# A change to a kernel

A Trainium2 kernel in Tile. Each change is traced through the code before it is run; then its result is given, and at the end why.

## The inputs

The reference program's inputs, by name, type and shape:

~~~text
x: float32 [4, 256, 256]
ctx_2048: float32 [4, 64, 256]
itok_BxS_0_1023: int32 [4, 256]
L0_xattn_ln_w: float32 [256]
L0_xattn_ln_b: float32 [256]
L0_xattn_wq: float32 [2048, 256]
L0_xattn_wq_scale: float32 []
L0_xattn_q_in_scale: float32 [256]
L0_xattn_wqx: float32 [2048, 256]
L0_xattn_wqx_scale: float32 []
L0_xattn_qx_in_scale: float32 [256]
L0_xattn_wk: float32 [1024, 256]
L0_xattn_wk_scale: float32 []
L0_xattn_k_in_scale: float32 [256]
L0_xattn_wv: float32 [1024, 256]
L0_xattn_wv_scale: float32 []
L0_xattn_v_in_scale: float32 [256]
L0_xattn_w_kv_x: float32 [2048, 256]
L0_xattn_qln_w: float32 [128]
L0_xattn_qln_b: float32 [128]
L0_xattn_kln_w: float32 [128]
L0_xattn_kln_b: float32 [128]
L0_xattn_qxln_w: float32 [128]
L0_xattn_qxln_b: float32 [128]
L0_xattn_kxln_w: float32 [128]
L0_xattn_kxln_b: float32 [128]
L0_xattn_wproj: float32 [256, 4096]
L0_xattn_proj_w_scale: float32 []
L0_xattn_proj_in_scale: float32 []
L0_xattn_proj_smooth: float32 [4096]
L0_ffn_gate_weight: float32 [32, 256]
L0_ffn_gate_up_proj: float32 [32, 192, 256]
L0_ffn_down_proj: float32 [32, 256, 96]
L0_ffn_similarity: float32 [32, 32]
L1_xattn_W_kvc: float32 [256, 64]
L1_xattn_W_dq: float32 [256, 96]
L1_xattn_W_uq: float32 [96, 2048]
L1_xattn_W_qr: float32 [96, 1024]
L1_xattn_W_uk: float32 [64, 2048]
L1_xattn_W_kr: float32 [64, 64]
L1_xattn_W_uv: float32 [64, 2048]
L1_xattn_W_o: float32 [2048, 256]
L1_ffn_wq_gate: int32 [704, 256]
L1_ffn_s_gate: float32 [704]
L1_ffn_wq_up: int32 [704, 256]
L1_ffn_s_up: float32 [704]
L1_ffn_wq_down: int32 [256, 704]
L1_ffn_s_down: float32 [256]
~~~

## The kernel

This version passes the check below. Parts that the changes do not touch are left out, as marked.

~~~python
import math
from contextlib import ExitStack
import concourse.bass as bass
from concourse import mybir
from concourse.masks import make_identity
F32 = mybir.dt.float32
F32R = mybir.dt.float32r
BF16 = mybir.dt.bfloat16
U16 = mybir.dt.uint16
U32 = mybir.dt.uint32
I32 = mybir.dt.int32
AF = mybir.ActivationFunctionType
# ... lines 13 to 15 left out
P = 128
B, S, H = 4, 256, 256
SC = 64
NT = B * S // P
KC = H // P
EPS = 1e-5
NH, D = 16, 128
# ... lines 23 to 27 left out
KVC, QC, R = 64, 96, 64
# ... lines 29 to 32 left out
COLS = {}
_at = 0
for _name, _n in (
    ("ln_w", 2), ("ln_b", 2), ("in_scale", 8),
    ("qln_w", 1), ("qln_b", 1), ("kln_w", 1), ("kln_b", 1),
    ("qxln_w", 1), ("qxln_b", 1), ("kxln_w", 1), ("kxln_b", 1),
    ("smooth", 32), ("s_gate", HC), ("s_up", HC),
    ("ws", 4), ("proj_in", 1), ("proj_w", 1),
):
    COLS[_name] = (_at, _n)
    _at += _n
NCOL = _at
def build(tc, ctx, t, out):
    nc = tc.nc
    const = ctx.enter_context(tc.tile_pool(name="const", bufs=1))
    small = ctx.enter_context(tc.tile_pool(name="small", bufs=3))
    ln = ctx.enter_context(tc.tile_pool(name="ln", bufs=2))
    psum = ctx.enter_context(tc.tile_pool(name="psum", bufs=8, space=PSUM))
    def bank(name):
        return psum.tile([P, 512], F32, tag="bank", name=name)
    xs = const.tile([P, NT, H], F32, name="xs")
    for n in range(NT):
        nc.sync.dma_start(xs[:, n, :], t["x"][n * P : (n + 1) * P, :])
    cols = const.tile([P, NCOL], F32, name="cols")
    nc.sync.dma_start(cols[:], t["cols"])
    ctxT = const.tile([P, KC, B * SC], F32, name="ctxT")
    nc.sync.dma_start(ctxT[:], t["ctxT"].rearrange("(k p) n -> p k n", p=P))
    def col(name, i=0, rows=P):
        at = COLS[name][0] + i
        return cols[:rows, at : at + 1]
    ident = const.tile([P, P], F32, name="ident")
    make_identity(nc, ident[:])
    mhalf = const.tile([P, 16], F32, name="mhalf")
    nc.gpsimd.memset(mhalf[:], -0.5)
# ... lines 67 to 72 left out
    def rstd_of(dst, var, name):
        n = var.shape[-1]
        ve = small.tile([P, n], F32, tag="ve", name=f"ve_{name}")
        nc.vector.tensor_scalar(ve[:], var, EPS, None, ALU.add)
        nc.gpsimd.tensor_tensor(dst, ve[:], mhalf[:, :n], ALU.pow)
    def layer_norm(dst, src, name):
        st = small.tile([P, 6], F32, tag="ln_st", name=f"ln_st_{name}")
        nc.vector.bn_stats(st[:], src)
        mv = small.tile([P, 2], F32, tag="ln_mv", name=f"ln_mv_{name}")
        nc.vector.bn_aggr(mv[:], st[:])
        rs = small.tile([P, 1], F32, tag="ln_rs", name=f"ln_rs_{name}")
        rstd_of(rs[:], mv[:, 1:2], name)
        nc.vector.tensor_scalar(dst, src, mv[:, 0:1], rs[:], ALU.subtract, ALU.mult)
    def transposed_rows(dst, name):
        for m in range(NT // 2):
            ps = bank(f"ps_{name}_{m}")
            psv = ps[:].rearrange("p (n k s) -> p n k s", n=2, k=KC)
            for i in range(2):
                n = 2 * m + i
                xn = ln.tile([P, H], F32, tag="xn", name=f"xn_{name}_{n}")
                layer_norm(xn[:], xs[:, n, :], f"{name}_{n}")
                for k in range(KC):
                    nc.tensor.transpose(psv[:, i, k, :], xn[:, k * P : (k + 1) * P], ident[:])
            dv = dst[:, :, 2 * m * P : (2 * m + 2) * P].rearrange("p k (n s) -> p n k s", n=2)
            for i in range(2):
                if i == 0:
                    nc.vector.tensor_copy(dv[:, i], psv[:, i])
                else:
                    nc.scalar.copy(dv[:, i], psv[:, i])
    def fp8_round(pool, dst, yb, shape, name):
        nc.vector.tensor_scalar(yb, yb, FP8_MAX, -FP8_MAX, ALU.min, ALU.max)
        cb = pool.tile([P, *shape], BF16, tag="fp8_c", bufs=2, name=f"fp8_c_{name}")
        nc.vector.tensor_scalar(cb[:].bitcast(U16), yb.bitcast(U16), 0x7F80, None, ALU.bitwise_and)
        nc.vector.tensor_scalar(cb[:], cb[:], 2.0**-6, 1.5 * 2.0**4, ALU.max, ALU.mult)
        nc.vector.tensor_tensor(yb, yb, cb[:], ALU.add)
        nc.gpsimd.tensor_tensor(dst, yb, cb[:], ALU.subtract)
    def softmax_rows(dst, src, scale, name):
        mx = small.tile([P, 8], F32, tag="sr_mx", name=f"sr_mx_{name}")
        nc.vector.tensor_reduce(mx[:], src, AX.X, ALU.max)
        nc.vector.tensor_tensor(dst, src, mx[:].unsqueeze(2).to_broadcast([P, 8, SC]), ALU.subtract)
        nc.scalar.activation(dst, dst, AF.Exp, scale=scale)
        sm = small.tile([P, 8], F32, tag="sr_sm", name=f"sr_sm_{name}")
        nc.vector.tensor_reduce(sm[:], dst, AX.X, ALU.add)
        nc.vector.reciprocal(sm[:], sm[:])
        nc.gpsimd.tensor_tensor(dst, dst, sm[:].unsqueeze(2).to_broadcast([P, 8, SC]), ALU.mult)
    with ExitStack() as l0:
        one = l0.enter_context(tc.tile_pool(name="l0one", bufs=1))
        wraw = l0.enter_context(tc.tile_pool(name="l0raw", bufs=2))
        wpool = l0.enter_context(tc.tile_pool(name="l0w", bufs=1))
        unit = l0.enter_context(tc.tile_pool(name="l0unit", bufs=2))
        stage = l0.enter_context(tc.tile_pool(name="l0stage", bufs=3))
        quant = l0.enter_context(tc.tile_pool(name="l0quant", bufs=2))
        prob = l0.enter_context(tc.tile_pool(name="l0prob", bufs=2))
# ... lines 126 to 131 stand in the diff
            cols[:, COLS["in_scale"][0] : COLS["in_scale"][0] + 8].rearrange("p (j k) -> p j k", k=KC),
            cols[:, COLS["ws"][0] : COLS["ws"][0] + 4].unsqueeze(2).to_broadcast([P, 4, KC]),
            ALU.mult,
        )
        r_sm = one.tile([P, 32], F32, name="r_sm")
        nc.vector.reciprocal(r_sm[:], cols[:, COLS["smooth"][0] : COLS["smooth"][0] + 32])
        pscale = one.tile([P, 1], F32, name="pscale")
        nc.vector.tensor_tensor(pscale[:], col("proj_in"), col("proj_w"), ALU.mult)
        qaff = one.tile([P, 4], F32, name="qaff")
        for i, name in enumerate(("qln_w", "qln_b", "qxln_w", "qxln_b")):
            nc.vector.tensor_scalar(qaff[:, i : i + 1], col(name), isd, None, ALU.mult)
        def halves(dst, src, j, name):
            for k in range(src.shape[1]):
                if j is None:
                    nc.scalar.copy(dst[:, k, 0, :], src[:, k, :])
                    nc.gpsimd.tensor_tensor(dst[:, k, 1, :], src[:, k, :], dst[:, k, 0, :].bitcast(F32), ALU.subtract)
                else:
                    nc.scalar.mul(dst[:, k, 0, :], src[:, k, :], sw[:, j, k : k + 1])
                    nc.vector.scalar_tensor_tensor(
# ... lines 151 to 161 stand in the diff
                at = (j * NH + 4 * c) * D
                nc.sync.dma_start(w[:], t["wproj"][at : at + 4 * D, :].rearrange("(h p) n -> p h n", p=P))
# ... lines 164 to 170 stand in the diff
        def output_weights(c):
            w = wpool.tile([P, 8, 2, H], F32R, tag="wp", name=f"wp2_{c}")
            for j in range(2):
# ... lines 174 to 224 stand in the diff
                cut = slice(h * D, (h + 1) * D)
                nc.scalar.activation(
                    qn[:, cut], src[:, cut], AF.Identity,
# ... lines 228 to 274 stand in the diff
                c, b = self.c, self.b
                name = f"{c}_{b}_{i}"
# ... lines 277 to 283 stand in the diff
                            nc.tensor.matmul(
                                dst, xq[:, j, k, tok], wt[:, k, m, :],
# ... lines 286 to 303 stand in the diff
                ps = []
                for i in range(2):
                    name = f"{self.name}_{g}_{i}"
                    sc = bank(f"ps_s_{name}")
                    for h in range(2):
                        nc.tensor.matmul(
                            sc[:, h * S : (h + 1) * S], self.qT[:, 2 * g + h, i * P : (i + 1) * P], self.kT[:, g, :],
                            start=True, stop=True,
                        )
                    nc.vector.tensor_reduce(
                        mx[:, 2 * i : 2 * i + 2], sc[:].rearrange("p (h s) -> p h s", h=2), AX.X, ALU.max, negate=True
                    )
                    p = prob.tile([P, 2, S], F32, tag="p", bufs=5, name=f"p_{name}")
                    ps.append(p)
                    for h in range(2):
                        at = slice(2 * i + h, 2 * i + h + 1)
                        nc.scalar.activation(
                            p[:, h, :], sc[:, h * S : (h + 1) * S], AF.Exp, bias=mx[:, at], accum_out=sm[:, at]
                        )
                rc = small.tile([P, 4], F32, tag="rc", name=f"rc_{self.name}_{g}")
                nc.vector.reciprocal(rc[:], sm[:])
                for i in range(2):
                    for h in range(2):
                        at = slice(2 * i + h, 2 * i + h + 1)
                        nc.gpsimd.tensor_scalar(ps[i][:, h, :], ps[i][:, h, :], rc[:, at], 1.0, ALU.mult, ALU.mult)
                self.ps[g] = ps
            def weighted(self, g):
                c, b, name = self.c, self.b, f"{self.name}_{g}"
                if self.cats[0] is None:
                    self.cats[0] = quant.tile([P, 4, S], BF16, tag="fp8_y", bufs=3, name=f"cat_{c}_{b}_0")
                ps = self.ps.pop(g)
                pT = prob.tile([P, 2, 2, S], F32, tag="pT", bufs=2, name=f"pT_{name}")
                for i in range(2):
                    pt = bank(f"ps_pt_{name}_{i}")
                    for m in range(2):
                        for h in range(2):
                            at = (2 * m + h) * P
                            nc.tensor.transpose(pt[:, at : at + P], ps[i][:, h, m * P : (m + 1) * P], ident[:])
                    nc.scalar.copy(
                        pT[:, :, :, i * P : (i + 1) * P], pt[:].rearrange("p (m h s) -> p m h s", m=2, h=2)
                    )
                self.pT = pT
            def gather(self, g):
                c, b = self.c, self.b
                o = bank(f"ps_o_{self.name}_{g}")
                for m in range(2):
                    nc.tensor.matmul(
                        o[:], self.v[:, m, g * D : (g + 1) * D], self.pT[:, m].rearrange("p h s -> p (h s)"),
                        start=(m == 0), stop=(m == 1),
                    )
                for h in range(2):
# ... lines 355 to 361 stand in the diff
                for i in range(2):
# ... lines 363 to 369 stand in the diff
            def cross_transpose(self):
                pt = bank(f"ps_xt_{self.name}")
                ptv = pt[:].rearrange("p (g s) -> p g s", g=2)
                for i in range(2):
                    for g in range(2):
                        at = 4 * i + 2 * g
                        nc.tensor.transpose(
                            ptv[:, g, i * P : (i + 1) * P], self.px[:, at : at + 2, :].rearrange("p h s -> p (h s)"), ident[:]
# ... lines 378 to 384 stand in the diff
                for g in range(2):
# ... lines 386 to 392 stand in the diff
                    for h in range(2):
                        hh = 2 * g + h
# ... lines 395 to 461 stand in the diff
    NK = B * SC
    def load(pool, name, shape, dtype=F32):
        a = pool.tile(shape, dtype, name=f"w_{name}")
        src = t[name]
        if len(shape) == 3:
            src = src.rearrange("(k p) n -> p k n", p=P)
        nc.sync.dma_start(a[:], src)
        return a
    mk = keep.tile([QC, B, NH, SC], F32, name="mk")
    vo = keep.tile([P, B, NP, H], F32, name="vo")
    krblk = keep.tile([P, B, 2, SC], F32, name="krblk")
    bad = keep.tile([P, NT, SC], F32, name="bad")
    with ExitStack() as l0:
        one = l0.enter_context(tc.tile_pool(name="moe1", bufs=1))
        work = l0.enter_context(tc.tile_pool(name="moe", bufs=3))
        wts = l0.enter_context(tc.tile_pool(name="moew", bufs=3))
        early = l0.enter_context(ExitStack())
        set1 = early.enter_context(tc.tile_pool(name="l1set", bufs=1))
        set2 = early.enter_context(tc.tile_pool(name="l1setw", bufs=2))
        w_kvc, w_uk = load(set1, "W_kvc2", [P, KC, 2 * KVC]), load(set1, "W_uk", [KVC, NH * D])
        w_uqT = load(set1, "W_uqT", [P, NH, QC])
        w_kr, w_krs = load(set1, "W_kr", [KVC, P]), load(set1, "W_krs", [KVC, P])
        cos, sin = load(keep, "cos", [P, S]), load(keep, "sin", [P, S])
        w_uvT, w_o = load(set1, "W_uvT2", [P, NH, 2 * KVC]), load(set1, "W_o", [P, NH, H])
        sel = one.tile([3 * NE, EC, P], BF16, name="sel")
        nc.sync.dma_start(sel[:], t["sel"].rearrange("e (c p) -> e c p", p=P))
        segi = load(keep, "seg", [P, NT], I32)
        identb = one.tile([P, P], BF16, name="identb")
        nc.vector.tensor_copy(identb[:], ident[:])
        offd = one.tile([P, P], F32, name="offd")
        nc.vector.tensor_scalar(offd[:], ident[:], -1.0, 1.0, ALU.mult, ALU.add)
        nc.vector.tensor_tensor(simb[:], simb[:], offd[:], ALU.mult)
        nc.vector.tensor_tensor(simb[:], simb[:], ident[:], ALU.add)
        iota = one.tile([P, NE], F32, name="iota")
        nc.gpsimd.iota(iota[:], [[1, NE]], base=0, channel_multiplier=0, allow_small_or_imprecise_dtypes=True)
        xT = one.tile([P, KC, B * S], F32, name="moe_xT")
        transposed_rows(xT, "m")
        ps = bank("ps_router")
        lg = ps[:, : NT * NE].rearrange("p (n e) -> p n e", n=NT)
        for n in range(NT):
            for k in range(KC):
                nc.tensor.matmul(
                    lg[:, n, :], xT[:, k, n * P : (n + 1) * P], gateT[:, k, :], start=(k == 0), stop=(k == KC - 1)
                )
        pr = one.tile([P, NT, NE], F32, name="pr")
        m8 = one.tile([P, NT], F32, name="m8")
        nc.vector.tensor_reduce(m8[:], lg, AX.X, ALU.max)
        nc.vector.tensor_tensor(pr[:], lg, m8[:].unsqueeze(2).to_broadcast([P, NT, NE]), ALU.subtract)
        nc.scalar.activation(pr[:], pr[:], AF.Exp)
        nc.vector.tensor_reduce(m8[:], pr[:], AX.X, ALU.add)
        nc.vector.reciprocal(m8[:], m8[:])
        nc.vector.tensor_tensor(pr[:], pr[:], m8[:].unsqueeze(2).to_broadcast([P, NT, NE]), ALU.mult)
        tv = one.tile([P, NT, TOPK], F32, name="tv")
        ti = one.tile([P, NT, TOPK], U32, name="ti")
# ... lines 516 to 518 left out
        tif = one.tile([P, NT * TOPK], F32, name="tif")
        nc.vector.tensor_copy(tif[:], ti[:].rearrange("p n k -> p (n k)"))
        oh = one.tile([P, NT, TOPK, NE], F32, name="oh")
        ohv = oh[:].rearrange("p n k e -> p (n k) e")
        nc.vector.tensor_tensor(
            ohv,
            tif[:].unsqueeze(2).to_broadcast([P, NT * TOPK, NE]),
            iota[:].unsqueeze(1).to_broadcast([P, NT * TOPK, NE]),
            ALU.is_equal,
        )
        wt = one.tile([P, NT, TOPK], F32, name="wt")
        nc.vector.tensor_reduce(m8[:], tv[:], AX.X, ALU.add)
        nc.vector.tensor_scalar(m8[:], m8[:], 1e-12, None, ALU.max)
        nc.vector.reciprocal(m8[:], m8[:])
        nc.vector.tensor_tensor(wt[:], tv[:], m8[:].unsqueeze(2).to_broadcast([P, NT, TOPK]), ALU.mult)
        cand = one.tile([P, NT, NSEL, NSEL], F32, name="cand")
        for m in range(2):
            pt = bank(f"ps_oh_{m}")
# ... lines 537 to 541 left out
            ohT = work.tile([P, 512], F32, tag="ohT", bufs=2, name=f"ohT_{m}")
            nc.scalar.copy(ohT[:], pt[:])
            rows = bank(f"ps_sim_{m}")
            for i in range(4):
                n = 4 * m + i
                cut = slice(i * P, (i + 1) * P)
                nc.tensor.matmul(rows[:, cut], ohT[:, cut], simb[:], start=True, stop=True)
                pd = work.tile([P, NSEL, NSEL, NE], F32, tag="pd", bufs=2, name=f"pd_{n}")
                nc.vector.tensor_tensor(
                    pd[:],
                    rows[:, cut].rearrange("p (j e) -> p j e", j=NSEL).unsqueeze(2).to_broadcast([P, NSEL, NSEL, NE]),
                    oh[:, n, :NSEL, :].unsqueeze(1).to_broadcast([P, NSEL, NSEL, NE]),
                    ALU.mult,
                )
                nc.vector.tensor_reduce(cand[:, n], pd[:], AX.X, ALU.add)
        cv = cand[:].rearrange("p n j i -> p (n j) i")
        NJ = NT * NSEL
        best = one.tile([P, NJ], F32, name="best")
        nc.vector.tensor_reduce(best[:], cv, AX.X, ALU.max)
        eq = one.tile([P, NJ, NSEL], F32, name="eq")
        nc.vector.tensor_tensor(eq[:], cv, best[:].unsqueeze(2).to_broadcast([P, NJ, NSEL]), ALU.is_equal)
        left = one.tile([P, NJ], F32, name="left")
        nc.vector.tensor_scalar(left[:], eq[:, :, 0], -1.0, 1.0, ALU.mult, ALU.add)
        for i in range(1, NSEL):
            nc.vector.tensor_tensor(eq[:, :, i], eq[:, :, i], left[:], ALU.mult)
            if i < NSEL - 1:
                nc.vector.tensor_tensor(left[:], left[:], eq[:, :, i], ALU.subtract)
        wu = one.tile([P, NJ], F32, name="wu")
        wuv = wu[:].rearrange("p (n j) -> p n j", n=NT)
        nc.vector.tensor_scalar(wu[:], best[:], THRESHOLD, None, ALU.is_ge)
        nc.vector.tensor_tensor(wuv, wuv, wt[:, :, NSEL:], ALU.mult)
        nc.vector.tensor_tensor(wt[:, :, NSEL:], wt[:, :, NSEL:], wuv, ALU.subtract)
        nc.vector.tensor_tensor(eq[:], eq[:], wu[:].unsqueeze(2).to_broadcast([P, NJ, NSEL]), ALU.mult)
        gain = one.tile([P, NT, NSEL], F32, name="gain")
        nc.vector.tensor_reduce(gain[:], eq[:].rearrange("p (n j) i -> p n i j", n=NT), AX.X, ALU.add)
        nc.vector.tensor_tensor(wt[:, :, :NSEL], wt[:, :, :NSEL], gain[:], ALU.add)
        nc.vector.tensor_tensor(
            ohv, ohv, wt[:].rearrange("p n k -> p (n k)").unsqueeze(2).to_broadcast([P, NT * TOPK, NE]), ALU.mult
        )
        cw = one.tile([P, NT, NE], F32, name="cw")
        nc.vector.tensor_reduce(cw[:], oh[:].rearrange("p n k e -> p n e k"), AX.X, ALU.add)
        ps = bank("ps_kvc")
        for k in range(KC):
            nc.tensor.matmul(ps[:, :NK], w_kvc[:, k, :], ctxT[:, k, :], start=(k == 0), stop=(k == KC - 1))
        kvT = set1.tile([KVC, NK], F32, name="kvT")
        nc.scalar.copy(kvT[:], ps[:KVC, :NK])
        kvblk = set1.tile([P, B, 2, SC], F32, name="kvblk")
        nc.gpsimd.memset(kvblk[:], 0.0)
        for i in range(2):
            rows = slice(i * KVC, (i + 1) * KVC)
            nc.scalar.copy(kvblk[rows, :, i, :], ps[rows, :NK].rearrange("p (b s) -> p b s", b=B))
        def key_pair(m):
            ps = bank(f"ps_kn_{m}")
            for i in range(2):
                h = 2 * m + i
                nc.tensor.matmul(
                    ps[:, i * NK : (i + 1) * NK], w_uk[:, h * D : (h + 1) * D], kvT[:], start=True, stop=True
                )
            kn = set2.tile([P, 2, NK], F32, tag="kn", bufs=3, name=f"l1kn_{m}")
            nc.scalar.copy(kn[:].rearrange("p h s -> p (h s)"), ps[:])
# ... lines 602 to 642 left out
        ps = bank("ps_kr")
# ... lines 644 to 647 left out
        for dst, tab, at in ((kr, cos, 0), (kr2, sin, NK)):
# ... lines 649 to 657 left out
        for i in range(2):
            rows = slice(i * R, (i + 1) * R)
# ... lines 660 to 692 left out
            pt = psum.tile([P, 512], BF16, tag="bank", name=f"ps_cw_{m}")
# ... lines 694 to 725 left out
        for half in range(2):
# ... lines 727 to 737 left out
            for m in range(2):
                xb = xs[:, 4 * half + 2 * m : 4 * half + 2 * m + 2, :].rearrange("p n d -> p (n d)")
                nc.vector.tensor_tensor(xb, ys[m][:], xb, ALU.add)
    late = ctx.enter_context(tc.tile_pool(name="late", bufs=1))
    with ExitStack() as l1:
        one = l1.enter_context(tc.tile_pool(name="l1one", bufs=1))
# ... lines 744 to 747 left out
        for half in range(2):
# ... lines 749 to 753 left out
        def rotated(b, hg):
# ... lines 755 to 757 left out
            for wt, tab, dst in ((w_qr, cos, qr), (w_qrs, sin, qr2)):
                ps = bank(f"ps_qr_{b}_{hg}")
                for i in range(2):
                    at = (2 * hg + i) * P
# ... lines 762 to 772 left out
        def scores(b, i, hh, qrs):
            mine = slice(i * P, (i + 1) * P)
            sc = bank(f"ps_ls_{b}_{i}_{hh}")
            nc.tensor.matmul(
                sc[:], qcT[:, (2 * b + i) * P : (2 * b + i + 1) * P],
                mk[:, b, 8 * hh : 8 * hh + 8, :].rearrange("p h s -> p (h s)"), start=True, stop=False,
            )
            for j in range(4):
                nc.tensor.matmul(
                    sc[:, j * P : (j + 1) * P], qrs[2 * hh + j // 2][:, j % 2, mine],
                    krblk[:, b].rearrange("p i s -> p (i s)"), start=False, stop=(j == 3),
                )
            p = work.tile([P, 8, SC], F32, tag="p", bufs=4, name=f"l1p_{b}_{i}_{hh}")
            nc.vector.tensor_tensor(
                p[:], sc[:].rearrange("p (h s) -> p h s", h=8),
                bad[:, 2 * b + i, :].unsqueeze(1).to_broadcast([P, 8, SC]), ALU.add,
            )
            softmax_rows(p[:], p[:], 1.0, f"l1_{b}_{i}_{hh}")
            return p
        def weighted(b, i, ps_):
            y = bank(f"ps_ly_{b}_{i}")
            for hh, p in enumerate(ps_):
                pt = bank(f"ps_lt_{b}_{i}_{hh}")
                for j in range(4):
                    nc.tensor.transpose(
                        pt[:, j * P : (j + 1) * P], p[:, 2 * j : 2 * j + 2, :].rearrange("p h s -> p (h s)"), ident[:]
                    )
                pT = work.tile([P, 4, P], F32, tag="pT", bufs=3, name=f"l1pT_{b}_{i}_{hh}")
                nc.scalar.copy(pT[:].rearrange("p j s -> p (j s)"), pt[:])
                for j in range(4):
                    nc.tensor.matmul(
                        y[:, :H], pT[:, j, :], vo[:, b, 4 * hh + j, :],
                        start=(hh == 0 and j == 0), stop=(hh == 1 and j == 3),
                    )
            n = 2 * b + i
            nc.vector.tensor_tensor(xs[:, n, :], y[:, :H], xs[:, n, :], ALU.add)
        waiting = []
        qrs = [rotated(0, hg) for hg in range(4)]
        for b in range(B):
            for i in range(2):
# ... lines 813 to 815 left out
                if waiting:
                    weighted(*waiting.pop())
                waiting.append((b, i, ps_))
        weighted(*waiting.pop())
    with ExitStack() as l1:
        one = l1.enter_context(tc.tile_pool(name="ffn1", bufs=1))
        work = l1.enter_context(tc.tile_pool(name="ffn", bufs=2))
        def less_zero_point(name, shape):
            qi = late.tile(shape, I32, name=f"i_{name}")
            wf = one.tile(shape, F32, name=f"w_{name}")
            rows = t[name].shape[0]
# ... lines 827 to 841 left out
        for half in range(2):
# ... lines 843 to 857 left out
        for half, hT in enumerate(hidden):
# ... lines 859 to 870 left out
def _layout(inputs):
# ... lines 872 to 900 left out
    half = R // 2
# ... lines 902 to 952 left out
~~~

## The check

Each version is built for the chip and then run in the instruction-level simulator with its race detector on. The run must end, and the outputs must be finite and agree with the reference within bounds. A version can fail by a data race, a semaphore race, a deadlock, NaN or inf, wrong values, a read of memory that it has not written, or a refusal by the build. The simulator fills memory that was never written with NaN and refuses most reads of bytes that still belong to an earlier tile. Tile gives a tile its slot at its first write; tiles of one tag take their slots in the order in which the code first writes them, while other ready work may be reordered; a deadlock over slots is found when the kernel is built. The race detector takes semaphore waits and drains, with what follows from them, as order. Queue order serves between TensorE's matmuls and transposes, except in the row-tile case below; on another engine it does not order a compute instruction's write after an earlier compute instruction's read, whatever the distance. It also counts as data races, when nothing orders them, two engines on one PSUM bank and 32-partition quadrant, reads included; two matmuls from different row tiles of one tiling mode into one bank and quadrant; and two Pool instructions in which different Q7 cores both read or both write the same 16 partitions, the cores being counted from each operand's start partition. A wait on an engine's compute instruction covers its earlier compute instructions. Most reads of SBUF or PSUM bytes last written under another tensor's name are refused, padding included.

## Change 1, to the kernel above

~~~diff
--- before.py
+++ after.py
@@ -126,6 +126,14 @@
         isd = 1.0 / math.sqrt(D)
         r_in = one.tile([P, 8], F32, name="r_in")
         nc.vector.reciprocal(r_in[:], cols[:, COLS["in_scale"][0] : COLS["in_scale"][0] + 8])
+        w_in = one.tile([P, 8], F32, name="w_in")
+        b_in = one.tile([P, 8], F32, name="b_in")
+        for dst, name in ((w_in, "ln_w"), (b_in, "ln_b")):
+            at = COLS[name][0]
+            nc.vector.tensor_tensor(
+                dst[:].rearrange("p (j k) -> p j k", k=KC), r_in[:].rearrange("p (j k) -> p j k", k=KC),
+                cols[:, at : at + KC].unsqueeze(1).to_broadcast([P, 4, KC]), ALU.mult,
+            )
         sw = one.tile([P, 4, KC], F32, name="sw")
         nc.vector.tensor_tensor(
             sw[:],
@@ -151,11 +159,13 @@
                         dst[:, k, 1, :], src[:, k, :], sw[:, j, k : k + 1], dst[:, k, 0, :].bitcast(F32), ALU.mult, ALU.subtract
                     )
         raws = {}
+        def load_raw(c, name, wide):
+            w = wraw.tile([P, KC, wide], F32, tag=f"raw{wide}", bufs=2 if wide == 512 else 3, name=f"{name}_{c}")
+            nc.sync.dma_start(w[:], t[name][:, c * wide : (c + 1) * wide].rearrange("(k p) n -> p k n", p=P))
+            raws[c, name] = w
         def load_weights(c):
-            for name, wide in (("wq", 512), ("wqx", 512), ("wk", 256), ("wv", 256), ("wkx", 256), ("wvx", 256)):
-                w = wraw.tile([P, KC, wide], F32, tag=f"raw{wide}", name=f"{name}_{c}")
-                nc.sync.dma_start(w[:], t[name][:, c * wide : (c + 1) * wide].rearrange("(k p) n -> p k n", p=P))
-                raws[c, name] = w
+            for name, wide in (("wq", 512), ("wk", 256), ("wv", 256), ("wqx", 512)):
+                load_raw(c, name, wide)
         def load_output(c):
             for j in range(2):
                 w = wraw.tile([P, 4, H], F32, tag="raw512", name=f"wp_{c}_{j}")
@@ -164,7 +174,7 @@
                 raws[c, "wp", j] = w
         def weights(c):
             w = {}
-            for j, (name, wide) in enumerate((("wq", 512), ("wqx", 512), ("wk", 256), ("wv", 256))):
+            for j, name, wide in ((0, "wq", 512), (2, "wk", 256), (3, "wv", 256), (1, "wqx", 512)):
                 w[name] = wpool.tile([P, KC, 2, wide], F32R, tag=name, name=f"{name}2_{c}")
                 halves(w[name], raws.pop((c, name)), j, f"{name}_{c}")
             return w
@@ -174,51 +184,52 @@
                 halves(w[:, 4 * j : 4 * j + 4], raws.pop((c, "wp", j)), None, f"wp_{c}_{j}")
             return w
         xq = one.tile([P, 4, KC, B * S], F32R, name="xq")
-        def quantize(b):
+        def normed_twice(dst, src, name):
+            st = small.tile([P, 6], F32, tag="ln_st", name=f"ln_st_{name}")
+            nc.vector.bn_stats(st[:], src)
+            mv = small.tile([P, 2], F32, tag="ln_mv", name=f"ln_mv_{name}")
+            nc.vector.bn_aggr(mv[:], st[:])
+            ve = small.tile([P, 1], F32, tag="ve", name=f"ve_{name}")
+            nc.vector.tensor_scalar(ve[:], mv[:, 1:2], 1.0 + EPS, EPS * EPS, ALU.mult, ALU.add)
+            rs = small.tile([P, 1], F32, tag="ln_rs", name=f"ln_rs_{name}")
+            nc.gpsimd.tensor_tensor(rs[:], ve[:], mhalf[:, :1], ALU.pow)
+            nc.vector.tensor_scalar(dst, src, mv[:, 0:1], rs[:], ALU.subtract, ALU.mult)
+        def rows(b):
             ps = bank(f"ps_ln_{b}")
             psv = ps[:].rearrange("p (k n s) -> p k n s", k=KC, n=2)
             for i in range(2):
                 n = 2 * b + i
                 xn = ln.tile([P, H], F32, tag="xn", name=f"xn_a_{n}")
-                layer_norm(xn[:], xs[:, n, :], f"a_{n}")
-                layer_norm(xn[:], xn[:], f"a2_{n}")
+                normed_twice(xn[:], xs[:, n, :], f"a_{n}")
                 for k in range(KC):
                     nc.tensor.transpose(psv[:, k, i, :], xn[:, k * P : (k + 1) * P], ident[:])
-            lnT = ln.tile([P, KC, S], F32, tag="lnT", name=f"lnT_{b}")
-            for k in range(KC):
-                nc.vector.tensor_scalar(
-                    lnT[:, k, :], ps[:, k * S : (k + 1) * S], col("ln_w", k), col("ln_b", k), ALU.mult, ALU.add
-                )
-            for half in range(2):
-                yb = quant.tile([P, 2, KC, S], BF16, tag="fp8_y", bufs=3, name=f"xy_{b}_{half}")
-                for i in range(2):
-                    for k in range(KC):
-                        j = (2 * half + i) * KC + k
-                        nc.scalar.mul(yb[:, i, k, :], lnT[:, k, :], r_in[:, j : j + 1])
-                fp8_round(
-                    quant,
-                    xq[:, 2 * half : 2 * half + 2, :, b * S : (b + 1) * S],
-                    yb[:],
-                    [2, KC, S],
-                    f"x_{b}_{half}",
-                )
-        def head_norms(st, n, name):
-            sm = small.tile([P, n], F32, tag="hn_sm", name=f"hn_sm_{name}")
-            nc.gpsimd.tensor_tensor(sm[:], st[:, :, 1], st[:, :, 4], ALU.add)
+            return ps
+        def quantize(b, half, ps):
+            yb = quant.tile([P, 2, KC, S], BF16, tag="fp8_y", bufs=3, name=f"xy_{b}_{half}")
+            for i in range(2):
+                for k in range(KC):
+                    j = (2 * half + i) * KC + k
+                    nc.scalar.activation(
+                        yb[:, i, k, :], ps[:, k * S : (k + 1) * S], AF.Identity,
+                        bias=b_in[:, j : j + 1], scale=w_in[:, j : j + 1],
+                    )
+            fp8_round(quant, xq[:, 2 * half : 2 * half + 2, :, b * S : (b + 1) * S], yb[:], [2, KC, S], f"x_{b}_{half}")
+        def head_norms(st, n, cuts, name):
+            ms = small.tile([P, n, 2], F32, tag="hn_ms", name=f"hn_ms_{name}")
+            nc.vector.tensor_tensor(ms[:], st[:, :, 1:3], st[:, :, 4:6], ALU.add)
             df = small.tile([P, n], F32, tag="hn_df", name=f"hn_df_{name}")
-            nc.gpsimd.tensor_tensor(df[:], st[:, :, 1], st[:, :, 4], ALU.subtract)
-            m2 = small.tile([P, n], F32, tag="hn_m2", name=f"hn_m2_{name}")
-            nc.gpsimd.tensor_tensor(m2[:], st[:, :, 2], st[:, :, 5], ALU.add)
-            nc.gpsimd.tensor_tensor(df[:], df[:], df[:], ALU.mult)
+            nc.vector.tensor_tensor(df[:], st[:, :, 1], st[:, :, 4], ALU.subtract)
+            nc.vector.scalar_tensor_tensor(df[:], df[:], D / 4.0, df[:], ALU.mult, ALU.mult)
             var = small.tile([P, n], F32, tag="hn_var", name=f"hn_var_{name}")
-            nc.vector.scalar_tensor_tensor(var[:], df[:], D / 4.0, m2[:], ALU.mult, ALU.add)
+            nc.vector.tensor_tensor(var[:], df[:], ms[:, :, 1], ALU.add)
             nc.vector.tensor_scalar(var[:], var[:], 1.0 / D, EPS, ALU.mult, ALU.add)
             rs = small.tile([P, n], F32, tag="hn_rs", name=f"hn_rs_{name}")
-            nc.gpsimd.tensor_tensor(rs[:], var[:], mhalf[:, :n], ALU.pow)
             nb = small.tile([P, n], F32, tag="hn_nb", name=f"hn_nb_{name}")
-            nc.vector.scalar_tensor_tensor(nb[:], sm[:], -0.5, rs[:], ALU.mult, ALU.mult)
+            for a, z in cuts:
+                nc.gpsimd.tensor_tensor(rs[:, a:z], var[:, a:z], mhalf[:, a:z], ALU.pow)
+                nc.vector.scalar_tensor_tensor(nb[:, a:z], ms[:, a:z, 0], -0.5, rs[:, a:z], ALU.mult, ALU.mult)
             return rs, nb
-        def normed_transpose(dst, src, nh, rs, nb, at, w, b, name):
+        def normed_transpose(dst, src, nh, rs, nb, at, w, b, name, split=None):
             qn = stage.tile([P, 4 * D], F32, tag="qn", name=f"qn_{name}")
             ps = bank(f"ps_t_{name}")
             for h in range(nh):
@@ -228,47 +239,52 @@
                     bias=nb[:, at + h : at + h + 1], scale=rs[:, at + h : at + h + 1],
                 )
                 nc.tensor.transpose(ps[:, cut], qn[:, cut], ident[:])
-            nc.vector.tensor_scalar(
-                dst, ps[:, : nh * D].rearrange("p (h s) -> p h s", h=nh), w, b, ALU.mult, ALU.add
-            )
+            if split is None:
+                made = ps[:, : nh * D].rearrange("p (h s) -> p h s", h=nh)
+            else:
+                made = ps[:, : nh * D].rearrange("p (m g s) -> p m g s", m=split[0], g=split[1])
+            nc.vector.tensor_scalar(dst, made, w, b, ALU.mult, ALU.add)
         ctx2 = one.tile([P, KC, B, 2, SC], F32, name="ctx2")
         for i in range(2):
             nc.gpsimd.tensor_copy(ctx2[:, :, :, i, :], ctxT[:].rearrange("p k (b s) -> p k b s", b=B))
+        kxs = one.tile([P, 4, 2, B * SC], F32, name="kxs")
+        vxs = one.tile([P, 4, B, 256], F32, name="vxs")
         def context(c):
             wkx, wvx = raws.pop((c, "wkx")), raws.pop((c, "wvx"))
-            kxT = unit.tile([P, 2, B * SC], F32, tag="kxT", name=f"kxT_{c}")
+            ps = bank(f"ps_kx_{c}")
             for m in range(2):
-                ps = bank(f"ps_kx_{c}_{m}")
                 for k in range(KC):
                     nc.tensor.matmul(
-                        ps[:, :256], ctxT[:, k, m * P : (m + 1) * P], wkx[:, k, :], start=(k == 0), stop=(k == KC - 1)
-                    )
-                st = small.tile([P, 2, 6], F32, tag="kx_st", name=f"kx_st_{c}_{m}")
-                for g in range(2):
-                    nc.vector.bn_stats(st[:, g, :], ps[:, g * D : (g + 1) * D])
-                rs, nb = head_norms(st, 2, f"kx_{c}_{m}")
-                normed_transpose(
-                    kxT[:, :, m * P : (m + 1) * P], ps, 2, rs, nb, 0, col("kxln_w"), col("kxln_b"), f"kx_{c}_{m}"
-                )
-            vx = unit.tile([P, B, 256], F32, tag="vx", name=f"vx_{c}")
+                        ps[:, m * 256 : (m + 1) * 256], ctxT[:, k, m * P : (m + 1) * P], wkx[:, k, :],
+                        start=(k == 0), stop=(k == KC - 1),
+                    )
+            st = small.tile([P, 4, 6], F32, tag="kx_st", name=f"kx_st_{c}")
+            for g in range(4):
+                nc.vector.bn_stats(st[:, g, :], ps[:, g * D : (g + 1) * D])
+            rs, nb = head_norms(st, 4, [(0, 4)], f"kx_{c}")
             for m in range(2):
-                ps = bank(f"ps_vx_{c}_{m}")
+                pv = bank(f"ps_vx_{c}_{m}")
                 for i in range(2):
                     b = 2 * m + i
                     for k in range(KC):
                         nc.tensor.matmul(
-                            ps[:, i * 256 : (i + 1) * 256], ctx2[:, k, b].rearrange("p i s -> p (i s)"), wvx[:, k, :],
+                            pv[:, i * 256 : (i + 1) * 256], ctx2[:, k, b].rearrange("p i s -> p (i s)"), wvx[:, k, :],
                             start=(k == 0), stop=(k == KC - 1),
                         )
-                nc.scalar.copy(vx[:, 2 * m : 2 * m + 2, :].rearrange("p b n -> p (b n)"), ps[:])
-            return kxT, vx
+                nc.scalar.copy(vxs[:, c, 2 * m : 2 * m + 2, :].rearrange("p b n -> p (b n)"), pv[:])
+            yield
+            normed_transpose(
+                kxs[:, c].rearrange("p g (m s) -> p m g s", m=2), ps, 4, rs, nb, 0, col("kxln_w"), col("kxln_b"),
+                f"kx_{c}", (2, 2),
+            )
+            yield
         class Unit:
             def __init__(self, c, b):
                 self.c, self.b, self.name = c, b, f"{c}_{b}"
                 self.qT = unit.tile([P, 4, S], F32, tag="qT", name=f"qT_{c}_{b}")
                 self.qxT = unit.tile([P, 4, S], F32, tag="qxT", name=f"qxT_{c}_{b}")
                 self.kT = unit.tile([P, 2, S], F32, tag="kT", name=f"kT_{c}_{b}")
-                self.v = unit.tile([P, 2, 256], F32, tag="v", name=f"v_{c}_{b}")
+                self.v = unit.tile([P, 2, 256], F32, tag="v", bufs=3, name=f"v_{c}_{b}")
                 self.made, self.ps = {}, {}
                 self.cats, self.catq = [None, None], [None, None]
             def project(self, i, w):
@@ -277,7 +293,7 @@
                 tok = slice((2 * b + i) * P, (2 * b + i + 1) * P)
                 pq, pqx, pkv = bank(f"ps_q_{name}"), bank(f"ps_qx_{name}"), bank(f"ps_kv_{name}")
                 for dst, j, wt in (
-                    (pq[:], 0, w["wq"]), (pqx[:], 1, w["wqx"]), (pkv[:, :256], 2, w["wk"]), (pkv[:, 256:], 3, w["wv"])
+                    (pq[:], 0, w["wq"]), (pkv[:, :256], 2, w["wk"]), (pkv[:, 256:], 3, w["wv"]), (pqx[:], 1, w["wqx"])
                 ):
                     for k in range(KC):
                         for m in range(2):
@@ -286,18 +302,18 @@
                                 start=(k == 0 and m == 0), stop=(k == KC - 1 and m == 1),
                             )
                 st = small.tile([P, 10, 6], F32, tag="st", name=f"st_{name}")
-                for src, at, nh in ((pq, 0, 4), (pqx, 4, 4), (pkv, 8, 2)):
+                for src, at, nh in ((pq, 0, 4), (pkv, 4, 2), (pqx, 6, 4)):
                     for h in range(nh):
                         nc.vector.bn_stats(st[:, at + h, :], src[:, h * D : (h + 1) * D])
                 nc.scalar.copy(self.v[:, i, :], pkv[:, 256:])
-                self.made[i] = (pq, pqx, pkv, *head_norms(st, 10, name))
+                self.made[i] = (pq, pqx, pkv, *head_norms(st, 10, [(0, 6), (6, 10)], name))
             def transpose(self, i):
                 name = f"{self.name}_{i}"
                 mine = slice(i * P, (i + 1) * P)
                 pq, pqx, pkv, rs, nb = self.made.pop(i)
                 normed_transpose(self.qT[:, :, mine], pq, 4, rs, nb, 0, qaff[:, 0:1], qaff[:, 1:2], f"q_{name}")
-                normed_transpose(self.kT[:, :, mine], pkv, 2, rs, nb, 8, col("kln_w"), col("kln_b"), f"k_{name}")
-                normed_transpose(self.qxT[:, :, mine], pqx, 4, rs, nb, 4, qaff[:, 2:3], qaff[:, 3:4], f"qx_{name}")
+                normed_transpose(self.kT[:, :, mine], pkv, 2, rs, nb, 4, col("kln_w"), col("kln_b"), f"k_{name}")
+                normed_transpose(self.qxT[:, :, mine], pqx, 4, rs, nb, 6, qaff[:, 2:3], qaff[:, 3:4], f"qx_{name}")
             def scores(self, g):
                 mx = small.tile([P, 4], F32, tag="mx", name=f"mx_{self.name}_{g}")
                 sm = small.tile([P, 4], F32, tag="sm", name=f"sm_{self.name}_{g}")
@@ -355,7 +371,7 @@
                     hh = 2 * g + h
                     j = 4 * c + hh
                     nc.scalar.mul(self.cats[0][:, hh, :], o[:, h * S : (h + 1) * S], r_sm[:, j : j + 1])
-            def cross_scores(self, kxT):
+            def cross_scores(self):
                 c, b = self.c, self.b
                 sc = bank(f"ps_xs_{c}_{b}")
                 scv = sc[:].rearrange("p (j s) -> p j s", j=8)
@@ -363,7 +379,7 @@
                     for h in range(4):
                         nc.tensor.matmul(
                             scv[:, 4 * i + h, :], self.qxT[:, h, i * P : (i + 1) * P],
-                            kxT[:, h // 2, b * SC : (b + 1) * SC], start=True, stop=True,
+                            kxs[:, c, h // 2, b * SC : (b + 1) * SC], start=True, stop=True,
                         )
                 self.px = prob.tile([P, 8, SC], F32, tag="px", bufs=2, name=f"px_{c}_{b}")
                 softmax_rows(self.px[:], scv, 1.0, f"x_{c}_{b}")
@@ -378,7 +394,7 @@
                         )
                 self.pxT = prob.tile([P, 2, S], F32, tag="pxT", bufs=2, name=f"pxT_{self.name}")
                 nc.vector.tensor_copy(self.pxT[:], ptv)
-            def cross_gather(self, vx):
+            def cross_gather(self):
                 c, b = self.c, self.b
                 self.cats[1] = quant.tile([P, 4, S], BF16, tag="fp8_y", bufs=3, name=f"cat_{c}_{b}_1")
                 os = [bank(f"ps_xo_{c}_{b}_{h}") for h in range(2)]
@@ -386,7 +402,7 @@
                     for h in range(2):
                         rows = slice(h * SC, (h + 1) * SC)
                         nc.tensor.matmul(
-                            os[h][:, g * S : (g + 1) * S], vx[rows, b, g * D : (g + 1) * D], self.pxT[rows, g, :],
+                            os[h][:, g * S : (g + 1) * S], vxs[rows, c, b, g * D : (g + 1) * D], self.pxT[rows, g, :],
                             start=True, stop=True,
                         )
                 for g in range(2):
@@ -395,67 +411,98 @@
                         j = NH + 4 * c + hh
                         nc.scalar.mul(self.cats[1][:, hh, :], os[h][:, g * S : (g + 1) * S], r_sm[:, j : j + 1])
             def round(self, j):
-                self.catq[j] = quant.tile([P, 4, S], F32R, tag="fp8_q", bufs=4, name=f"catq_{self.name}_{j}")
+                self.catq[j] = quant.tile([P, 4, S], F32R, tag=f"fp8_q{j}", bufs=1, name=f"catq_{self.name}_{j}")
                 fp8_round(quant, self.catq[j][:], self.cats[j][:], [4, S], f"cat_{self.name}_{j}")
-            def output(self, wp):
-                y = bank(f"ps_y_{self.name}")
+            def output(self, j, wp):
+                if j == 1:
+                    self.y = bank(f"ps_y_{self.name}")
                 for i in range(2):
-                    for n in range(8):
-                        j, h = 1 - n // 4, n % 4
+                    for h in range(4):
                         for m in range(2):
                             nc.tensor.matmul(
-                                y[:, i * H : (i + 1) * H], self.catq[j][:, h, i * P : (i + 1) * P],
-                                wp[:, 4 * j + h, m, :], start=(n == 0 and m == 0), stop=(n == 7 and m == 1),
+                                self.y[:, i * H : (i + 1) * H], self.catq[j][:, h, i * P : (i + 1) * P],
+                                wp[:, 4 * j + h, m, :], start=(j == 1 and i == 0 and h == 0 and m == 0),
+                                stop=(j == 0 and h == 3 and m == 1), skip_group_check=True,
                             )
-                xb = xs[:, 2 * self.b : 2 * self.b + 2, :].rearrange("p n d -> p (n d)")
-                nc.vector.scalar_tensor_tensor(xb, y[:], pscale[:], xb, ALU.mult, ALU.add)
+                if j == 0:
+                    xb = xs[:, 2 * self.b : 2 * self.b + 2, :].rearrange("p n d -> p (n d)")
+                    nc.vector.scalar_tensor_tensor(xb, self.y[:], pscale[:], xb, ALU.mult, ALU.add)
         order = [(c, b) for c in range(4) for b in range(B)]
-        w, wp, kv, us = {}, {}, {}, {}
+        w, wp, us = {}, {}, {}
+        load_raw(0, "wkx", 256)
+        load_raw(0, "wvx", 256)
         load_weights(0)
-        quantize(0)
+        ps = rows(0)
+        quantize(0, 0, ps)
         w[0] = weights(0)
-        kv[0] = context(0)
+        quantize(0, 1, ps)
+        kx = [context(0)]
+        next(kx[0])
+        ps = rows(1)
+        us[0] = Unit(0, 0)
+        us[0].project(0, w[0])
+        next(kx[0])
         load_output(0)
+        for c in range(1, 4):
+            load_raw(c, "wkx", 256)
+            load_raw(c, "wvx", 256)
+        quantize(1, 0, ps)
+        us[0].transpose(0)
+        us[0].project(1, w[0])
+        quantize(1, 1, ps)
+        kx.append(context(1))
+        next(kx[1])
+        us[0].transpose(1)
+        next(kx[1])
         wp[0] = output_weights(0)
-        us[0] = Unit(0, 0)
-        for i in range(2):
-            us[0].project(i, w[0])
-            us[0].transpose(i)
-        for u, (c, b) in enumerate(order):
-            now, last = us[u], us.pop(u - 1, None)
-            after = None
+        for u in range(len(order) + 1):
+            now, last, after = us.get(u), us.pop(u - 1, None), None
+            c, b = order[u] if now else (None, None)
             if u + 1 < len(order):
-                if c == 0 and b + 1 < B:
-                    quantize(b + 1)
                 after = us[u + 1] = Unit(*order[u + 1])
                 after.project(0, w[after.c])
-            now.scores(0)
-            now.cross_scores(kv[c][0])
             if last is not None:
-                last.output(wp[last.c])
-                if last.c != c:
+                last.weighted(1)
+                last.cross_transpose()
+            if now is not None:
+                now.scores(0)
+            if last is not None:
+                last.gather(1)
+                last.cross_gather()
+                last.round(0)
+            if now is not None:
+                now.cross_scores()
+            if last is not None:
+                last.round(1)
+            if u < 2:
+                kx.append(context(u + 2))
+                next(kx[-1])
+                ps = rows(u + 2)
+                quantize(u + 2, 0, ps)
+            if after is not None:
+                after.transpose(0)
+                after.project(1, w[after.c])
+            if u < 2:
+                next(kx[-1])
+                quantize(u + 2, 1, ps)
+            if b == 0 and c < 3:
+                load_weights(c + 1)
+            if b == 2 and c < 3:
+                w[c + 1] = weights(c + 1)
+            if now is not None:
+                now.scores(1)
+                now.weighted(0)
+            if last is not None:
+                last.output(1, wp[last.c])
+            if now is not None:
+                now.gather(0)
+            if last is not None:
+                last.output(0, wp[last.c])
+                if now is not None and last.c != c:
                     load_output(c)
                     wp[c] = output_weights(c)
             if after is not None:
-                after.transpose(0)
-                after.project(1, w[after.c])
-            now.scores(1)
-            now.weighted(0)
-            now.cross_transpose()
-            now.gather(0)
-            now.cross_gather(kv[c][1])
-            now.round(1)
-            if b == 1 and c < 3:
-                load_weights(c + 1)
-            if after is not None:
                 after.transpose(1)
-            now.weighted(1)
-            if b == 2 and c < 3:
-                w[c + 1] = weights(c + 1)
-                kv[c + 1] = context(c + 1)
-            now.gather(1)
-            now.round(0)
-        us.pop(len(order) - 1).output(wp[3])
     keep = ctx.enter_context(tc.tile_pool(name="l1keep", bufs=1))
     scale = 1.0 / math.sqrt(D + R)
     NP = NH // 2
~~~

### Trace

1. The diff in order.
   - Adds `w_in` and `b_in` `[P, 8]`, the products of `r_in` with ln_w and ln_b.
   - Adds `load_raw`: tag `raw512` with 2 slots, `raw256` with 3. `load_weights` now loads wq, wk, wv, wqx; wkx and wvx are loaded apart.
   - `weights` follows the same new order.
   - `quantize` splits into `rows` (one bank) and two halves. `normed_twice` folds two norms into one.
   - `head_norms` moves work to Vector and takes `cuts`. The stat columns are reordered: q 0-3, k 4-5, qx 6-9.
   - `context` becomes a generator writing `kxs[:, c]` and `vxs[:, c]`. `v` has 3 slots.
   - `fp8_q` becomes `fp8_q0` and `fp8_q1`, one slot each. `output` is split by j and keeps bank `self.y` between its calls.
   - The main loop has 17 trips and is software-pipelined. `load_weights(c + 1)` moves to b == 0, ahead of `load_output(c)`.

2. Folded norm. The first norm gives variance v/(v+EPS), and the second rstd is (v/(v+EPS)+EPS)^-0.5. The product is (v + EPS·v + EPS²)^-0.5, and the code has `1.0 + EPS, EPS * EPS`. Equal. The affine is (x·ln_w + ln_b)·r_in, matching `scale=w_in`, `bias=b_in`. Only float32 roundings ahead of the bf16 rounding differ slightly.

3. `head_norms`. `ms[:, :, 0]` is the sum of the half means and `ms[:, :, 1]` the sum of the M2 terms. df becomes df²·D/4, and their sum is the old `var`. The cuts (0,6),(6,10) cover all 10 columns, and `mhalf` has 16. `transpose` uses 0, 4, 6, which match `(pq, 0, 4), (pkv, 4, 2), (pqx, 6, 4)`. Values agree.

4. Context. Bank `ps` holds column m·256 + g·128, so `"p (m g s) -> p m g s"` matches the destination view `"p g (m s) -> p m g s"`. `kxs` slice c is complete after the second `next`. Generators 0 and 1 finish before the loop, 2 at u=0 and 3 at u=1, whereas c=1 is first read at u=4. Written before read.

5. Is the y group intact over two calls? The first matmul of j=1, i=0 has start and clears the bank bits; i=1 columns then overwrite on clear bits, and j=0 accumulates. The Trainium skill's PSUM page states this: one first_mm per bank, with later disjoint columns overwriting. `gather(0)` between the calls uses another bank. Sound.

6. Banks live in code order against 8. At u=1: project(0) takes 3, `cross_gather` 2 more, giving 5. Later 3 + ps_kx + rows + one transpose = 6. At `output(1)`: 3 + y + gather's o = 5. No excess by count alone.

7. Other tags. `v`: last, now and after make 3 of 3. `p`: at `scores(1)` 4 of 5. `fp8_y`: last's two cats at most, then one yb, within 3. `fp8_q0/1`: round at trip u, read at trip u, one slot is enough. `qT` and `kT`: now and after, 2 of 2.

8. `raw256` with 3 slots. The sequence is wkx0, wvx0, wk0, wv0, wkx1, wvx1, wkx2, wvx2, wkx3, wvx3, wk1, wv1. wv0 waits for the first of wkx0, wvx0 and wk0 to be freed, by `context(0)` or by `weights(0)`'s halves of wk0, none of which read wv0. wvx2 waits for `context(1)`, wvx3 for `context(2)` at u=0, and wv1 for `context(3)` at u=1. None of those readers needs a later raw256 tile. The chain drains.

9. `raw512` with 2 slots. The sequence starts wq0, wqx0, wp_0_0, wp_0_1, then wq1, wqx1 at u=0, freed by `weights(1)` at u=2. At u=4, now=(1,0) and last=(0,3). The code reaches `if b == 0 and c < 3: load_weights(c + 1)` first, writing wq_2 and wqx_2. Only later does `last.c != c` run `load_output(c)`, writing wp_1_0 and wp_1_1 with `tag="raw512"`. So wq_2 and wqx_2 take both slots ahead of wp_1_0.

10. Question: what frees wq_2 or wqx_2? Their only readers are `halves` in `weights(2)`, at `b == 2`, u=6. These write `wpool` tiles of tags wq and wqx. `wpool` has `bufs=1`, so wq2_2 waits for the last reader of wq2_1. Those readers are the projections of units 4 to 7; unit 7 = (1,3) is projected at u=6 by `after.project(0, w[after.c])` and `after.project(1, ...)`. wqx_2 depends on the same projections.

11. Can unit 7's projections run without wp_1? By data they can, but each first-writes three tiles of tag `bank`. Tiles of that tag are first written in code order. At u=5, `last.output(1, wp[last.c])` for unit 4 makes `self.y = bank(...)`, first written by matmuls reading `wp[:, 4 * j + h, m, :]` of wp2_1. That write comes before u=6's `ps_q_1_3_0`.

12. wp2_1 at 4..7 is filled by `halves` from raw wp_1_1, which needs a raw512 slot. The circle closes: wp_1_* waits for wq_2/wqx_2 to be freed; that waits for wq2_2/wqx2_2 to be written; that waits for unit 7's projections; those wait in tag order behind y of unit 4; y waits for wp2_1, which waits for wp_1_1. Reordering other ready work breaks none of these edges.

13. Check against the earlier order: there, at u=4 `load_output(1)` preceded `load_weights(2)` (b == 1, u=5), so wp_1 got its slots first. At u=0 of the new code, `load_output(0)` and `output_weights(0)` are ahead of `load_weights(1)`, so the first round is free of the circle. It first appears at u=4.

14. Space: kxs 8 KiB and vxs 16 KiB are added, v and raw256 add 2 each, and kxT 4, vx 8, lnT 4 and fp8_q 8 go. Net is about +4 KiB; the total cannot be formed from the printed lines. Operands are legal: Pool touches only SBUF, and the activations' bias and scale are `[P, 1]` SBUF columns.

15. Weighing. Values, bank bits and lifetimes hold. The raw512 order at u=4 makes a slot cycle on every schedule that keeps tag order, and it is met at build. The forecast is a deadlock.

Verdict before the run: it deadlocks (chance of passing: 4 in 100).

### Result

The version deadlocked.

~~~text
DeadlockException: Deadlock detected!
Tile wk2_2_2817 (needed by I-2818, InstActivation from kernel.py::157) is waiting for a slot of tag 'wk' of pool 'l0w' (bufs=1); all of that tag's slots are held by wk2_1_1500.
Tile wv_3_3470 (needed by I-3471, InstDMACopy from kernel.py::164) is waiting for a slot of tag 'raw256' of pool 'l0raw' (bufs=3); all of that tag's slots are held by wk_2_2151, wk_3_3468, wv_2_2153.
Tile wp_1_0_2232 (needed by I-2233, InstDMACopy from kernel.py::173) is waiting for a slot of tag 'raw512' of pool 'l0raw' (bufs=2); all of that tag's slots are held by wq_2_2149, wqx_2_2155.
Tile wq2_2_2812 (needed by I-2813, InstActivation from kernel.py::157) is waiting for a slot of tag 'wq' of pool 'l0w' (bufs=1); all of that tag's slots are held by wq2_1_1495.
Tile wv2_2_2822 (needed by I-2823, InstActivation from kernel.py::157) is waiting for a slot of tag 'wv' of pool 'l0w' (bufs=1); all of that tag's slots are held by wv2_1_1505.
Tile wqx2_2_2827 (needed by I-2828, InstActivation from kernel.py::157) is waiting for a slot of tag 'wqx' of pool 'l0w' (bufs=1); all of that tag's slots are held by wqx2_1_1510.
If the tiles on a line above must be live at the same time, raise bufs= for their tag or give some of them another tag.
  line 997, in kernel: nc, arrays = program(inputs)
  line 992, in program: with tile.TileContext(nc) as tc, ExitStack() as ctx:
~~~

## Trying a fix

Steps 9 to 12 found this circle. Line three of the message shows wp_1_0_2232 waiting while wq_2_2149 and wqx_2_2155 hold both raw512 slots; lines one, four, five and six show weights(2) stuck behind the wpool tiles of c = 1. The wv_3_3470 wait is a consequence.

~~~diff
--- before.py
+++ after.py
@@ -486,5 +486,5 @@
                 next(kx[-1])
                 quantize(u + 2, 1, ps)
-            if b == 0 and c < 3:
+            if b == 1 and c < 3:
                 load_weights(c + 1)
             if b == 2 and c < 3:
~~~

load_output(1) at u=4 now precedes load_weights(2) at u=5, and the same holds for c = 2 and 3. The wp tiles take slots freed by weights(c) and release them through output_weights(c), which waits only for earlier outputs. The raw256 order is unchanged, and weights(c + 1) still follows its loads by one trip. No bytes are added. The remaining risk is an unseen space total, or a race or wrong value that the build failure hid. Chance of passing: 85 in 100.

The patched version passed the check.

The run bears out the cause and shows no second fault; the patched version was not run on a chip. The patch cures the fault. It puts back the condition `b == 1` that stood before the change, so it gives up the one trip by which the change loaded the weights earlier; the rest of the change stays. Corrections: of "c = 2 and 3" only c = 2 applies, since `c < 3` bars a load of weights 4; "still follows its loads by one trip" was two before the patch. Moving the load behind `load_output(c)` within the b == 0 trip is another, untested place.

## Why change 1 failed

Tiles of one tag get their slots in the order of their first writes in the code, as the check states. Once all slots of a tag are taken, one of the tiles that hold them must therefore be freeable without any tile that still waits for a slot of that tag. Before the change, the condition `if b == 1` put each later pair of output loads, and the copies that release them, one trip ahead of the next weight load.

The slot waits are in the message. The link through tag `bank` is not; it comes from the code and the stated order rule.

On a chip. The build stops while the instructions are being ordered, so no program exists and nothing reaches a chip.

The trace in hindsight. The forecast of a deadlock was right. Steps 9 to 12 decided it and hold; the bank-order link of step 11 is likely, since the message does not name it. The pass of the patched version settles, for the simulator, the doubts left by the bank counts of step 6, the `raw256` chain of step 8 and the space of step 14, whose total rested on left-out lines. Step 13 agrees with the message, which names only tiles of later rounds.

To carry over. When a prefetch moves earlier past another load of the same pool tag, list the tag's first writes in the new order. Then follow whether the tiles that now come first can be freed without the load that they overtook, through `bufs=1` outputs and the order of the bank tag as well.
